# A change to a kernel

A Trainium2 kernel in raw Bass. Each change is traced through the code before it is run; then its result is given, and at the end why.

## The inputs

From the reference program:

~~~python
kernel_name = 'mk_conv_seq_d2_conv_nchw256_r4_1c3e29'
~~~

The reference program's inputs, by name, type and shape:

~~~text
x: float32 [32, 64, 16, 16]
L0_conv_gamma: float32 [64]
L0_conv_beta: float32 [64]
L1_conv_tm1_w: float32 [4, 64, 3, 3]
L1_conv_tm1_b: float32 [4]
L1_conv_tr1_w: float32 [2, 64, 3, 3]
L1_conv_tr1_b: float32 [2]
L1_conv_dcn1_w: float32 [64, 64, 3, 3]
L1_conv_bn1_g: float32 [64]
L1_conv_bn1_b: float32 [64]
L1_conv_tm2_w: float32 [4, 64, 3, 3]
L1_conv_tm2_b: float32 [4]
L1_conv_tr2_w: float32 [2, 64, 3, 3]
L1_conv_tr2_b: float32 [2]
L1_conv_dcn2_w: float32 [64, 64, 3, 3]
L1_conv_bn2_g: float32 [64]
L1_conv_bn2_b: float32 [64]
~~~

## The kernel

This version passes the check below. Parts that the changes do not touch are left out, as marked.

~~~python
from contextlib import ExitStack
import concourse.bass as bass
from concourse import mybir
F32 = mybir.dt.float32
F16 = mybir.dt.float16
U32 = mybir.dt.uint32
ALU = mybir.AluOpType
ACT = mybir.ActivationFunctionType
AX_X = mybir.AxisListType.X
P = 128
B, C, H, W = 32, 64, 16, 16
HW = H * W
PAIRS = B // 2
TAPS = 9
HALVES = HW // P
ROWS_PER_CHUNK = P // W
PH, PW = H + 2, W + 2
OFFS = 6
TILE_COLS = 32
EPS = 1e-5
GROUP = 2
FEATS = 40
TAPS_PER_BLOCK = 3
BLOCKS = TAPS // TAPS_PER_BLOCK
BLOCK_ROWS = TAPS_PER_BLOCK * FEATS
SPOTS = 2 * HALVES * TAPS
COORDS = 2 * SPOTS
HALF_COORDS = COORDS // HALVES
ROUND_TO_EVEN_INT = 1.5 * 2.0 ** 24
ROUND_TO_2_M11 = 1.5 * 2.0 ** 12
PART = 2.0 ** 11
STEPS = 10
UNITS = 2 * TAPS
TAP_PAIRS = 5
BUILD_RING = 3
S_RING = 6
FEAT_OPS = 12
BN_OPS = 8
CONSTS = dict(ident=(0, 128), fold=(128, 256), combine=(256, 292), grid=(292, 292 + 2 * COORDS),
              evens=(436, 444), iota=(444, 508))
CONST_COLS = 508
def units_of(step):
    if step < 8:
        k = 2 * (step // 2)
        return [(2 * step, k, step % 2), (2 * step + 1, k + 1, step % 2)]
    return [(8 + step, TAPS - 1, step % 2)]
def step_of(unit):
    return unit // 2 if unit < 16 else unit - 8
def wait(eng, sem, value):
    if isinstance(value, int) and value <= 0:
        return
    eng.wait_ge(sem, value)
def for_pairs(eng, first, body):
    body(first, 0, 0)
    body(first + 1, 1, 1)
    with eng.Fori(1, PAIRS // 2 - 1) as i:
        body(2 * i + first, 0, None)
        body(2 * i + first + 1, 1, None)
    body(first + PAIRS - 2, 0, PAIRS - 2)
    body(first + PAIRS - 1, 1, PAIRS - 1)
def program(nc, x, consts, consts16, conv_w, conv_b, dcn_w, dcn_w8, vecs, out):
    x_dram = x.rearrange("(t i) c h w -> (i c) t (h w)", i=2)
    out_dram = out.rearrange("(t i) c h w -> (i c) t (h w)", i=2)
    with ExitStack() as ctx:
        def sb(name, shape, dt=F32):
            return ctx.enter_context(nc.sbuf_tensor(name, shape, dt))
        def ps(name, shape, dt=F32):
            return ctx.enter_context(nc.psum_tensor(name, shape, dt))
        def sem(name):
            return ctx.enter_context(nc.semaphore(name))
        xs = sb("xs", [P, PAIRS, HW])
        raw = sb("raw", [P, PAIRS, HW])
        cst = sb("cst", [P, CONST_COLS])
        cst16 = sb("cst16", [P, P + 2 * TAPS_PER_BLOCK * P], F16)
        wc = sb("wc", [P, 2, TAPS, TILE_COLS])
        bc = sb("bc", [P, 2])
        wf = sb("wf", [P, 2, 4, C])
# ... lines 78 to 83 left out
        near = sb("near", [P, COORDS, 2])
        dist = sb("dist", [P, COORDS])
        hat = sb("hat", [P, COORDS, 2])
        corner = sb("corner", [P, SPOTS, 4])
        corner_rest = sb("corner_rest", [P, SPOTS, 4])
        feats = sb("feats", [P, SPOTS, FEATS], F16)
        feat_rows = sb("feat_rows", [P, 2, BLOCKS, 2 * HW], F16)
        pix = sb("pix", [P, 2, HALVES, P])
        S = sb("S", [P, S_RING, 2 * HW])
        U_sb = sb("U_sb", [P, 2, 2 * HW])
        sums = sb("sums", [P, 2, PAIRS])
# ... lines 95 to 113 left out
        build_ps = ps("build_ps", [P, BUILD_RING, 512])
        U_ps = ps("U_ps", [P, 2, 512])
        acc_ps = ps("acc_ps", [P, 512])
        side_ps = ps("side_ps", [P, 2, HW])
        feat_ps = ps("feat_ps", [P, 2, 512], F16)
# ... lines 119 to 122 left out
        evens = cst[:, CONSTS["evens"][0]:CONSTS["evens"][1]]
# ... lines 124 to 131 left out
        cleared = sem("cleared")
# ... lines 133 to 148 left out
        pix_copied = sem("pix_copied")
        feat_step = sem("feat_step")
        feats_turned = sem("feats_turned")
        feats_copied = sem("feats_copied")
        built = sem("built")
        S_by_act = sem("S_by_act")
        S_by_dve = sem("S_by_dve")
        sampled = sem("sampled")
# ... lines 157 to 168 left out
        block = ctx.enter_context(nc.Block())
        @block.sync
        def _(sp):
            for g in range(4):
                sp.dma_start(xs[:, 4 * g:4 * g + 4, :], x_dram[:, 4 * g:4 * g + 4, :]).then_inc(x_in[g], 16)
                if g == 0:
                    sp.dma_start(cst[:, :], consts).then_inc(consts_in, 16)
            sp.dma_start(cst16[:, :], consts16).then_inc(consts_in, 16)
            for j in range(PAIRS // 2):
                sp.wait_ge(rectified, j + 1)
                sp.dma_start(out_dram[:, 2 * j:2 * j + 2, :], raw[:, 2 * j:2 * j + 2, :]).then_inc(stored, 16)
            sp.wait_ge(stored, 16 * (PAIRS // 2))
        @block.gpsimd
        def _(pool):
            pool.memset(wc[:, :, :, :], 0.0).then_inc(cleared, 1)
            pool.memset(wf8[:, :, :], 0.0).then_inc(cleared, 1)
            pool.memset(bc[:, :], 0.0).then_inc(cleared, 1)
            pool.memset(pick[:, :], 0.0).then_inc(cleared, 1)
            pool.memset(xpad[0][:, :, :], 0.0).then_inc(cleared, 1)
            pool.memset(xpad[1][:, :, :], 0.0).then_inc(cleared, 1)
            pool.wait_ge(cleared, 3)
            for i in range(2):
                rows = slice(i * C, (i + 1) * C)
                pool.dma_start(vec[rows, :], vecs).then_inc(weights_in, 16)
                for layer in range(2):
                    pool.dma_start(wc[rows, layer, :, i * OFFS:(i + 1) * OFFS], conv_w[:, layer, :, :]).then_inc(weights_in, 16)
                pool.dma_start(bc[i * OFFS:(i + 1) * OFFS, :], conv_b).then_inc(weights_in, 16)
                pool.dma_start(wf8[rows, :, i * C:(i + 1) * C], dcn_w8).then_inc(weights_in, 16)
            pool.dma_start(wf[:, :, :, :], dcn_w).then_inc(weights_in, 16)
            def flatten(T, parity):
                wait(pool, padded, T + 1)
                wait(pool, pix_turned, T - 1)
                pool.sem_inc(pool_gate, 1)
                pool.tensor_copy(xflat[parity][:, :].rearrange("p (h w) -> p h w", w=W),
                                 xpad[parity][:, 1:H + 1, 1:W + 1]).then_inc(flattened, 1)
            for layer in range(2):
                first = PAIRS * layer
                if layer == 1:
                    pool.wait_ge(padded, PAIRS)
                    for t in range(PAIRS):
                        pool.tensor_scalar(xs[:, t, :], xs[:, t, :], scale0[:, t:t + 1], shift0[:, t:t + 1],
                                           ALU.mult, ALU.add).then_inc(residual, 1)
                flatten(first, 0)
                flatten(first + 1, 1)
                with pool.Fori(1, PAIRS // 2) as i:
                    flatten(2 * i + first, 0)
                    flatten(2 * i + first + 1, 1)
        @block.scalar
        def _(act):
# ... lines 218 to 232 left out
            def pad(T, parity, t, layer):
                wait(act, conv_done, T - 1)
                wait(act, flattened, T - 1)
                inner = xpad[parity][:, 1:H + 1, 1:W + 1]
                if layer == 0:
                    act.activation(inner, xs[:, t, :].rearrange("p (h w) -> p h w", w=W), ACT.Identity,
                                   bias=shift0[:, bass.ds(t, 1)], scale=scale0[:, bass.ds(t, 1)]).then_inc(padded, 1)
                else:
                    act.activation(inner, raw[:, t, :].rearrange("p (h w) -> p h w", w=W), ACT.Relu,
                                   bias=bshift[:, 0:1], scale=bscale[:, 0:1]).then_inc(padded, 1)
            def copy_conv(T, layer):
                wait(act, conv_done, T + 1)
                wait(act, places_done, T)
                act.activation(conv_sb[:, :], side_ps[:, 0, :], ACT.Identity, bias=bc[:, layer:layer + 1]).then_inc(conv_copied, 1)
            def copy_pix(T, parity):
                wait(act, places_done, T + 1)
                wait(act, sampled, STEPS * (T - 1))
                act.activation(pix[:, parity, :, :], side_ps[:, 1, :].rearrange("p (a q) -> p a q", a=HALVES),
                               ACT.Copy).then_inc(pix_copied, 1)
            def rectify(T, step):
                for u, _, _ in units_of(step):
                    if u % 2 == 0:
                        wait(act, built, UNITS * T + u + 1)
                        old = u - S_RING if u >= S_RING else u - S_RING + UNITS
                        wait(act, sampled, STEPS * (T if u >= S_RING else T - 1) + step_of(old) + 1)
                        act.activation(S[:, u % S_RING, :], build_ps[:, u % BUILD_RING, :], ACT.Relu).then_inc(S_by_act, 1)
            def copy_U(T, parity, kp):
                wait(act, sampled, STEPS * T + 2 * kp + 2)
                wait(act, summed, TAP_PAIRS * T + kp - 1)
                g = (parity + kp) % 2
                n = 2 * HW if kp < TAP_PAIRS - 1 else HW
                act.activation(U_sb[:, g, 0:n], U_ps[:, g, 0:n], ACT.Copy).then_inc(U_copied, 1)
            for layer in range(2):
                first = PAIRS * layer
                if layer == 0:
                    act.wait_ge(norm0_ready, 1)
                    act.wait_ge(cleared, 6)
                    act.wait_ge(weights_in, 16 * 11)
                else:
                    act.wait_ge(bn_dve, 5)
# ... lines 273 to 275 left out
                pad(first + 1, 1, 1, layer)
                copy_conv(first, layer)
                copy_pix(first, 0)
                rectify(first, 0)
                def body(T, parity, index):
                    last = index == PAIRS - 1
                    t = T - first
                    for s in range(STEPS):
                        if s < STEPS - 1:
                            rectify(T, s + 1)
                        elif not last:
                            rectify(T + 1, 0)
                        if s % 2 == 1:
                            copy_U(T, parity, s // 2)
                        if s == 1 and not last:
                            copy_conv(T + 1, layer)
                        if s == 2 and not last:
                            copy_pix(T + 1, 1 - parity)
                        if s == 5 and (index is None or index < PAIRS - 2):
                            pad(T + 2, parity, t + 2, layer)
                for_pairs(act, first, body)
            act.wait_ge(bn_dve, BN_OPS + 5)
            act.activation(bsmall[:, 5:6], bsmall[:, 4:5], ACT.Sqrt).then_inc(bn_std, 1)
            act.wait_ge(bn_ready, 2)
            for j in range(PAIRS // 2):
                act.wait_ge(joined, j + 1)
                two = raw[:, 2 * j:2 * j + 2, :]
                act.activation(two, two, ACT.Relu, bias=bshift[:, 1:2]).then_inc(rectified, 1)
        @block.tensor
        def _(pe):
# ... lines 306 to 335 left out
            def conv(T, parity, layer):
                wait(pe, padded, T + 1)
                wait(pe, feat_step, FEAT_OPS * (T - 1) + 1)
                for k in range(TAPS):
                    dy, dx = k // 3, k % 3
                    for g in range(4) if k == TAPS - 1 else (k % 4,):
                        rows = (slice(g * H // 4, (g + 1) * H // 4) if k == TAPS - 1 else slice(0, H))
                        mm = pe.matmul(side_ps[32 * g:32 * g + 32, 0, rows.start * W:rows.stop * W], wc[:, layer, k, :],
                                       xpad[parity][:, rows.start + dy:rows.stop + dy, dx:dx + W],
                                       start=(k < 4), stop=(k == TAPS - 1), skip_group_check=True)
                mm.then_inc(conv_done, 1)
            def places(T):
                wait(pe, conv_copied, T + 1)
                for h in range(HALVES):
                    mm = pe.matmul(side_ps[:, 0, h * HALF_COORDS:(h + 1) * HALF_COORDS],
                                   conv_sb[:, h * P:(h + 1) * P], combine, start=True, stop=True)
                mm.then_inc(places_done, 1)
            def turn_pix(T, parity):
                wait(pe, flattened, T + 1)
                wait(pe, conv_copied, T + 1)
                for h in range(HALVES):
                    mm = pe.transpose(side_ps[:, 1, h * P:(h + 1) * P], xflat[parity][:, h * P:(h + 1) * P], ident)
                mm.then_inc(pix_turned, 1)
            def turn_feats(T, part):
                if part == 0:
                    wait(pe, feat_step, FEAT_OPS * (T + 1))
                wait(pe, feats_copied, 2 * T + part)
                for kb in ((0, 1), (2,))[part]:
                    turn_block(kb)
            def turn_block(kb):
                for h in range(HALVES):
                    for i in range(2):
                        spot = (h * 2 + i) * TAPS + kb * TAPS_PER_BLOCK
                        q = i * HALVES + h
                        mm = pe.transpose(feat_ps[0:BLOCK_ROWS, kb % 2, q * P:(q + 1) * P],
                                          feats[:, spot:spot + TAPS_PER_BLOCK, :].rearrange("p t f -> p (t f)"), ident16)
                if kb > 0:
                    mm.then_inc(feats_turned, 1)
            def build(T, parity, step):
                for u, k, chunk in units_of(step):
                    kb, j = k // TAPS_PER_BLOCK, k % TAPS_PER_BLOCK
                    if u in (0, 12):
                        wait(pe, feats_copied, 2 * T + 1 + u // 12)
                    v = u - BUILD_RING
                    wait(pe, S_by_act if v % 2 == 0 else S_by_dve, TAPS * T + v // 2 + 1)
                    col = P + (2 * j + chunk) * P
                    pe.matmul(build_ps[:, u % BUILD_RING, :], cst16[0:BLOCK_ROWS, col:col + P],
                              feat_rows[0:BLOCK_ROWS, parity, kb, :], start=True, stop=True).then_inc(built, 1)
            def sample(T, parity, step):
                kp, chunk = step // 2, step % 2
                us = units_of(step)
                for u, _, _ in us:
                    wait(pe, S_by_act if u % 2 == 0 else S_by_dve, TAPS * T + u // 2 + 1)
                if step == 0:
                    wait(pe, pix_copied, T + 1)
                if chunk == 0:
                    wait(pe, U_copied, TAP_PAIRS * T + kp - 1)
                g = (parity + kp) % 2
                for i in range(2):
                    for n, (u, _, _) in enumerate(us):
                        tile, half = (n, i) if len(us) == 2 else (i, 0)
                        mm = pe.matmul(U_ps[tile * C:(tile + 1) * C, g, half * HW:(half + 1) * HW],
                                       pix[:, parity, chunk, i * C:(i + 1) * C],
                                       S[:, u % S_RING, i * HW:(i + 1) * HW],
                                       start=(chunk == 0 and half == 0), stop=(chunk == 1 and (half == 1 or len(us) == 1)))
                mm.then_inc(sampled, 1)
            def sum_taps(T, parity, kp, layer):
                wait(pe, U_copied, TAP_PAIRS * T + kp + 1)
# ... lines 404 to 410 left out
                else:
                    mm = pe.matmul(acc_ps[:, 0:HW], wf8[:, layer, :], U_sb[:, g, 0:HW], start=False, stop=True,
                                   skip_group_check=True)
                mm.then_inc(summed, 1)
            for layer in range(2):
                first = PAIRS * layer
                conv(first, 0, layer)
                turn_pix(first, 0)
                places(first)
                turn_feats(first, 0)
                turn_feats(first, 1)
                build(first, 0, 0)
                def body(T, parity, index):
                    last = index == PAIRS - 1
                    for s in range(STEPS):
                        if s < STEPS - 1:
                            build(T, parity, s + 1)
                        elif not last:
                            build(T + 1, 1 - parity, 0)
                        if s == 0 and not last:
                            conv(T + 1, 1 - parity, layer)
                        if s == 2 and not last:
                            turn_pix(T + 1, 1 - parity)
                            places(T + 1)
                        if s == 7 and not last:
                            turn_feats(T + 1, 0)
                        if s == 8 and not last:
                            turn_feats(T + 1, 1)
                        sample(T, parity, s)
                        if s == 0 and index != 0:
                            sum_taps(T - 1, 1 - parity, TAP_PAIRS - 1, layer)
                        if s in (2, 4, 6, 8):
                            sum_taps(T, parity, s // 2 - 1, layer)
                for_pairs(pe, first, body)
                sum_taps(first + PAIRS - 1, 1, TAP_PAIRS - 1, layer)
                pe.wait_ge(bn_dve, BN_OPS * layer + 1)
                pe.matmul(side_ps[:, 1, 0:1], fold, bmv[:, 0:1], start=True, stop=True).then_inc(bn_folded, 1)
                pe.wait_ge(bn_dve, BN_OPS * layer + 4)
                pe.matmul(side_ps[:, 1, 1:2], fold, bsmall[:, 2:3], start=True, stop=True).then_inc(bn_folded, 1)
        @block.vector
        def _(dve):
            for g in range(4):
                dve.wait_ge(x_in[g], 16)
                dve.reduce_sum(sums[:, 0, 4 * g:4 * g + 4], xs[:, 4 * g:4 * g + 4, :], AX_X)
            dve.wait_ge(norms, 1)
            dve.tensor_scalar(rinv[:, :], rinv[:, :], 1e-12, None, ALU.max).then_inc(setup_dve, 1)
            dve.wait_ge(setup_dve, 1)
            dve.reciprocal(rinv[:, :], rinv[:, :]).then_inc(setup_dve, 1)
# ... lines 459 to 470 left out
            dve.scalar_tensor_tensor(out=neg_cos[:, :], in0=neg_cos[:, :], scalar=-1.0, in1=neg_cos[:, :],
                                     op0=ALU.mult, op1=ALU.min).then_inc(setup_dve, 1)
            dve.wait_ge(setup_dve, 6)
            dve.max(top8[:, :], neg_cos[:, :]).then_inc(setup_dve, 1)
            dve.wait_ge(setup_dve, 7)
            dve.max_index(top8_at[:, :], top8[:, :], neg_cos[:, :]).then_inc(setup_dve, 1)
            dve.wait_ge(setup_dve, 8)
            dve.tensor_copy(partner[:, :], top8_at[:, GROUP - 1:GROUP]).then_inc(setup_dve, 1)
            dve.wait_ge(setup_dve, 9)
            dve.wait_ge(cleared, 6)
            for i in range(2):
                rows = slice(i * C, (i + 1) * C)
                dve.tensor_scalar(pick[rows, rows], iota[rows, :], partner[rows, :], None, ALU.is_equal).then_inc(setup_dve, 1)
            dve.wait_ge(gram_step, PAIRS // 2 + 2)
            dve.tensor_tensor(pick_t[:, :], side_ps[:, 1, 0:P], ident, ALU.add).then_inc(setup_dve, 1)
            dve.wait_ge(gram_step, PAIRS // 2 + 3)
            dve.tensor_scalar(gmean[:, :, :], side_ps[:, 0, 0:2 * PAIRS].rearrange("p (a t) -> p a t", a=2),
                              1.0 / (GROUP * HW), None, ALU.mult).then_inc(setup_dve, 1)
            dve.wait_ge(setup_dve, 13)
            dve.tensor_tensor(gvar[:, :], gmean[:, 0, :], gmean[:, 0, :], ALU.mult).then_inc(setup_dve, 1)
# ... lines 491 to 496 left out
            dve.wait_ge(weights_in, 16 * 11)
            dve.tensor_scalar(scale0[:, :], gstd[:, :], vec[:, 0:1], None, ALU.mult).then_inc(setup_dve, 1)
            dve.wait_ge(setup_dve, 17)
            dve.tensor_tensor(shift0[:, :], gmean[:, 0, :], scale0[:, :], ALU.mult).then_inc(setup_dve, 1)
            dve.wait_ge(setup_dve, 18)
            dve.tensor_scalar(shift0[:, :], shift0[:, :], -1.0, vec[:, 1:2], ALU.mult, ALU.add).then_inc(norm0_ready, 1)
            def features(T, ops):
                done = FEAT_OPS * T
                for op in ops:
                    if op > 1:
                        dve.wait_ge(feat_step, done + op - 1)
                    if op == 1:
                        dve.wait_ge(places_done, T + 1)
                        dve.wait_ge(pix_copied, T + 1)
                        ins = dve.tensor_tensor(place[:, :, :],
                                                side_ps[:, 0, 0:COORDS].unsqueeze(2).broadcast_to([P, COORDS, 2]),
                                                grid, ALU.add)
                    elif op == 2:
                        ins = dve.tensor_scalar(place[:, :, :], place[:, :, :], -2.0, float(H), ALU.max, ALU.min)
                    elif op == 3:
                        ins = dve.tensor_scalar(near[:, :, :], place[:, :, :], ROUND_TO_EVEN_INT, -ROUND_TO_EVEN_INT,
                                                ALU.add, ALU.add)
                    elif op == 4:
                        ins = dve.tensor_tensor(dist[:, :], place[:, :, 0], near[:, :, 0], ALU.subtract)
                    elif op == 5:
                        ins = dve.scalar_tensor_tensor(out=hat[:, :, 1], in0=dist[:, :], scalar=-1.0, in1=dist[:, :],
                                                       op0=ALU.mult, op1=ALU.max)
                    elif op == 6:
                        ins = dve.tensor_scalar(hat[:, :, 0], hat[:, :, 1], -1.0, 1.0, ALU.mult, ALU.add)
                    elif op == 7:
                        hats = hat[:, :, :].rearrange("p (t c) e -> p t c e", c=2)
                        ins = dve.tensor_tensor(corner[:, :, :].rearrange("p t (a b) -> p t a b", a=2),
                                                hats[:, :, 0, :].unsqueeze(3).broadcast_to([P, SPOTS, 2, 2]),
                                                hats[:, :, 1, :].unsqueeze(2).broadcast_to([P, SPOTS, 2, 2]), ALU.mult)
                    elif op == 8:
                        wait(dve, feats_turned, 2 * T)
                        ins = dve.tensor_scalar(feats[:, :, 32:36], corner[:, :, :], ROUND_TO_2_M11, -ROUND_TO_2_M11,
                                                ALU.add, ALU.add)
                    elif op == 9:
                        ins = dve.tensor_tensor(corner_rest[:, :, :], corner[:, :, :], feats[:, :, 32:36], ALU.subtract)
                    elif op in (11, 12):
                        spots = slice((op - 11) * SPOTS // 2, (op - 10) * SPOTS // 2)
                        shape = [P, SPOTS // 2, 4, 8]
                        ins = dve.tensor_tensor(
                            feats[:, spots, 0:32].rearrange("p t (a m) -> p t a m", m=8),
                            near[:, :, :].rearrange("p (t c) e -> p t (c e)", c=2)[:, spots, :].unsqueeze(3).broadcast_to(shape),
                            evens.unsqueeze(1).unsqueeze(1).broadcast_to(shape), ALU.not_equal)
                    else:
                        ins = dve.tensor_scalar(feats[:, :, 36:40], corner_rest[:, :, :], PART, None, ALU.mult)
                    ins.then_inc(feat_step, 1)
            def copy_feats(T, parity, part):
                wait(dve, feats_turned, 2 * T + part + 1)
                if part == 0:
                    wait(dve, built, UNITS * (T - 1))
                blocks, n = ((slice(0, 2), 2), (slice(2, 3), 1))[part]
                dve.tensor_copy(feat_rows[0:BLOCK_ROWS, parity, blocks, :], feat_ps[0:BLOCK_ROWS, 0:n, :]).then_inc(feats_copied, 1)
            def rectify(T, step):
                for u, _, _ in units_of(step):
                    if u % 2 == 1:
                        wait(dve, built, UNITS * T + u + 1)
                        old = u - S_RING if u >= S_RING else u - S_RING + UNITS
                        wait(dve, sampled, STEPS * (T if u >= S_RING else T - 1) + step_of(old) + 1)
                        dve.tensor_scalar(S[:, u % S_RING, :], build_ps[:, u % BUILD_RING, :], 0.0, None,
                                          ALU.max).then_inc(S_by_dve, 1)
            def finish(T, parity, t):
                wait(dve, summed, TAP_PAIRS * (T + 1))
                dve.tensor_copy(raw[:, t, :], acc_ps[:, 0:HW]).then_inc(raw_ready, 1)
                dve.bn_stats(bstats[:, t, :], acc_ps[:, 0:HW]).then_inc(raw_ready, 1)
            for layer in range(2):
                first = PAIRS * layer
                features(first, range(1, FEAT_OPS + 1))
                copy_feats(first, 0, 0)
                copy_feats(first, 0, 1)
                rectify(first, 0)
                def body(T, parity, index):
                    last = index == PAIRS - 1
                    for s in range(STEPS):
                        if s < STEPS - 1:
                            rectify(T, s + 1)
                        elif not last:
                            rectify(T + 1, 0)
                        if s == 1 and index != 0:
                            finish(T - 1, 1 - parity, T - 1 - first)
                        if not last:
                            if s == 3:
                                features(T + 1, (1, 2, 3))
                            if s == 4:
                                features(T + 1, (4, 5, 6))
                            if s == 4:
                                features(T + 1, (7, 8, 9, 10))
                            if s in (5, 6):
                                features(T + 1, (6 + s,))
                            if s == 7:
                                copy_feats(T + 1, 1 - parity, 0)
                            if s == 8:
                                copy_feats(T + 1, 1 - parity, 1)
                for_pairs(dve, first, body)
                finish(first + PAIRS - 1, 1, PAIRS - 1)
                dve.wait_ge(raw_ready, 2 * PAIRS * (layer + 1))
                dve.bn_aggr(bmv[:, :], bstats[:, :, :].rearrange("p t s -> p (t s)")).then_inc(bn_dve, 1)
                dve.wait_ge(bn_folded, 2 * layer + 1)
                dve.tensor_scalar(bsmall[:, 0:1], side_ps[:, 1, 0:1], 0.5, None, ALU.mult).then_inc(bn_dve, 1)
                dve.wait_ge(bn_dve, BN_OPS * layer + 2)
                dve.tensor_tensor(bsmall[:, 1:2], bmv[:, 0:1], bsmall[:, 0:1], ALU.subtract).then_inc(bn_dve, 1)
                dve.wait_ge(bn_dve, BN_OPS * layer + 3)
                dve.scalar_tensor_tensor(out=bsmall[:, 2:3], in0=bsmall[:, 1:2], scalar=bsmall[:, 1:2], in1=bmv[:, 1:2],
# ... lines 603 to 621 left out
def shape_constants():
    import numpy as np
    part = np.arange(P)
    c = np.zeros((P, CONST_COLS), np.float32)
    def put(name, a):
        c[:, CONSTS[name][0]:CONSTS[name][1]] = a
# ... lines 628 to 645 left out
    put("grid", grid.reshape(P, -1))
    put("evens", 2.0 * np.arange(8))
    put("iota", np.arange(C))
    c16 = np.zeros((P, P + 2 * TAPS_PER_BLOCK * P), np.float16)
    c16[:, :P] = np.eye(P)
    for j in range(TAPS_PER_BLOCK):
        for chunk in range(HALVES):
            row, col = chunk * ROWS_PER_CHUNK + part // W, part % W
            m = np.zeros((P, P), np.float32)
            for axis, at in enumerate((row, col)):
                for odd in range(2):
                    for n in range(8):
                        m[j * FEATS + axis * 16 + odd * 8 + n] = -2.0 * (at == 2 * n + odd)
            for a in range(2):
                for b in range(2):
                    mine = (row % 2 == a) & (col % 2 == b)
                    m[j * FEATS + 32 + 2 * a + b] = mine
                    m[j * FEATS + 36 + 2 * a + b] = mine / PART
            at = P + (2 * j + chunk) * P
            c16[:, at:at + P] = m
    return c, c16
def kernel(**inputs):
    import numpy as np
    import concourse.bacc as bacc
    from concourse.bass_utils import run_bass_kernel_spmd as run
    a = {name: np.asarray(v) for name, v in inputs.items()}
    consts, consts16 = shape_constants()
    conv_w = np.stack([np.concatenate([a[f"L1_conv_tm{n}_w"], a[f"L1_conv_tr{n}_w"]]).reshape(OFFS, C, TAPS).transpose(1, 2, 0)
                       for n in (1, 2)], axis=1)
    conv_b = np.stack([np.concatenate([a[f"L1_conv_tm{n}_b"], a[f"L1_conv_tr{n}_b"]]) for n in (1, 2)], axis=1)
    taps = [a[f"L1_conv_dcn{n}_w"].reshape(C, C, TAPS).transpose(2, 1, 0) for n in (1, 2)]
    dcn_w = np.stack([w[0:8].reshape(4, 2, C, C).transpose(1, 2, 0, 3).reshape(P, 4, C) for w in taps], axis=1)
    dcn_w8 = np.stack([w[8] for w in taps], axis=1)
    vecs = np.stack([a["L0_conv_gamma"], a["L0_conv_beta"], a["L1_conv_bn1_g"], a["L1_conv_bn1_b"],
                     a["L1_conv_bn2_g"], a["L1_conv_bn2_b"]], axis=1)
    nc = bacc.Bacc("TRN2", target_bir_lowering=False, num_devices=1)
    arrays, args = {}, []
    for name, v in (("x", a["x"]), ("consts", consts), ("consts16", consts16), ("conv_w", conv_w), ("conv_b", conv_b),
                    ("dcn_w", dcn_w), ("dcn_w8", dcn_w8), ("vecs", vecs)):
        v = np.ascontiguousarray(v)
        arrays[f"in_{name}"] = v
        args.append(nc.dram_tensor(f"in_{name}", v.shape, mybir.dt.from_np(v.dtype), kind="ExternalInput").ap())
    args.append(nc.dram_tensor("out_0", (B, C, H, W), F32, kind="ExternalOutput").ap())
    program(nc, *args)
    return run(nc, [arrays], core_ids=[0]).results[0]["out_0"]
~~~

## The check

Each version is built for the chip and then run in the instruction-level simulator with its race detector on. The run must end, and the outputs must be finite and agree with the reference within bounds. A version can fail by a data race, a semaphore race, a deadlock, NaN or inf, wrong values, a read of memory that it has not written, or a refusal by the build. The simulator fills memory that was never written with NaN and refuses most reads of bytes that still belong to an earlier tile. The race detector takes semaphore waits and drains, with what follows from them, as order. Queue order serves between TensorE's matmuls and transposes, except in the row-tile case below; on another engine it does not order a compute instruction's write after an earlier compute instruction's read, whatever the distance. It also counts as data races, when nothing orders them, two engines on one PSUM bank and 32-partition quadrant, reads included; two matmuls from different row tiles of one tiling mode into one bank and quadrant; and two Pool instructions in which different Q7 cores both read or both write the same 16 partitions, the cores being counted from each operand's start partition. A wait on an engine's compute instruction covers its earlier compute instructions. Most reads of SBUF or PSUM bytes last written under another tensor's name are refused, padding included.

## Change 1, to the kernel above

~~~diff
--- before.py
+++ after.py
@@ -19,22 +19,26 @@
 TILE_COLS = 32
 EPS = 1e-5
 GROUP = 2
-FEATS = 40
-TAPS_PER_BLOCK = 3
-BLOCKS = TAPS // TAPS_PER_BLOCK
+ROW_FLAGS, COL_FLAGS, COARSE, REST = slice(0, 16), slice(16, 48), slice(48, 52), slice(52, 56)
+FEATS = 56
+TAPS_PER_BLOCK = 2
+BLOCK_FIRST_TAP = (0, 2, 4, 6, 7)
+BLOCKS = len(BLOCK_FIRST_TAP)
 BLOCK_ROWS = TAPS_PER_BLOCK * FEATS
 SPOTS = 2 * HALVES * TAPS
 COORDS = 2 * SPOTS
 HALF_COORDS = COORDS // HALVES
 ROUND_TO_EVEN_INT = 1.5 * 2.0 ** 24
-ROUND_TO_2_M11 = 1.5 * 2.0 ** 12
+ROUND_TO_2_M12 = 1.5 * 2.0 ** 11
 PART = 2.0 ** 11
 STEPS = 10
 UNITS = 2 * TAPS
 TAP_PAIRS = 5
 BUILD_RING = 3
 S_RING = 6
-FEAT_OPS = 12
+FEAT_OPS = 16
+TURNS = 3
+ACT_SLABS, DVE_SLABS = 10, 8
 BN_OPS = 8
 CONSTS = dict(ident=(0, 128), fold=(128, 256), combine=(256, 292), grid=(292, 292 + 2 * COORDS),
               evens=(436, 444), iota=(444, 508))
@@ -46,6 +50,8 @@
     return [(8 + step, TAPS - 1, step % 2)]
 def step_of(unit):
     return unit // 2 if unit < 16 else unit - 8
+def block_of(tap):
+    return (tap // 2, tap % 2) if tap < TAPS - 1 else (BLOCKS - 1, 1)
 def wait(eng, sem, value):
     if isinstance(value, int) and value <= 0:
         return
@@ -71,7 +77,7 @@
         xs = sb("xs", [P, PAIRS, HW])
         raw = sb("raw", [P, PAIRS, HW])
         cst = sb("cst", [P, CONST_COLS])
-        cst16 = sb("cst16", [P, P + 2 * TAPS_PER_BLOCK * P], F16)
+        cst16 = sb("cst16", [P, P + TAPS_PER_BLOCK * P], F16)
         wc = sb("wc", [P, 2, TAPS, TILE_COLS])
         bc = sb("bc", [P, 2])
         wf = sb("wf", [P, 2, 4, C])
@@ -88,7 +94,10 @@
         corner_rest = sb("corner_rest", [P, SPOTS, 4])
         feats = sb("feats", [P, SPOTS, FEATS], F16)
         feat_rows = sb("feat_rows", [P, 2, BLOCKS, 2 * HW], F16)
-        pix = sb("pix", [P, 2, HALVES, P])
+        row_sign = sb("row_sign", [P, SPOTS, 2])
+        col_flags = sb("col_flags", [P, SPOTS, 16])
+        minus2 = sb("minus2", [P, 1])
+        pix = sb("pix", [P, 2, HALVES + 1, P])
         S = sb("S", [P, S_RING, 2 * HW])
         U_sb = sb("U_sb", [P, 2, 2 * HW])
         sums = sb("sums", [P, 2, PAIRS])
@@ -186,6 +195,7 @@
             pool.memset(pick[:, :], 0.0).then_inc(cleared, 1)
             pool.memset(xpad[0][:, :, :], 0.0).then_inc(cleared, 1)
             pool.memset(xpad[1][:, :, :], 0.0).then_inc(cleared, 1)
+            pool.memset(minus2[:, :], -2.0).then_inc(cleared, 1)
             pool.wait_ge(cleared, 3)
             for i in range(2):
                 rows = slice(i * C, (i + 1) * C)
@@ -247,15 +257,23 @@
             def copy_pix(T, parity):
                 wait(act, places_done, T + 1)
                 wait(act, sampled, STEPS * (T - 1))
-                act.activation(pix[:, parity, :, :], side_ps[:, 1, :].rearrange("p (a q) -> p a q", a=HALVES),
+                act.activation(pix[:, parity, 0:HALVES, :], side_ps[:, 1, :].rearrange("p (a q) -> p a q", a=HALVES),
                                ACT.Copy).then_inc(pix_copied, 1)
+                act.activation(pix[:, parity, HALVES, :], side_ps[:, 1, P:2 * P], ACT.Copy, scale=-1.0).then_inc(pix_copied, 1)
+            def copy_feats(T, parity, turn):
+                wait(act, feats_turned, TURNS * T + turn + 1)
+                if turn == 1:
+                    wait(act, built, TAPS * (T - 1))
+                n = 2 if turn == 1 else 1
+                act.activation(feat_rows[0:BLOCK_ROWS, parity, 2 * turn:2 * turn + n, :], feat_ps[0:BLOCK_ROWS, 0:n, :],
+                               ACT.Copy).then_inc(feats_copied, 1)
             def rectify(T, step):
-                for u, _, _ in units_of(step):
-                    if u % 2 == 0:
-                        wait(act, built, UNITS * T + u + 1)
-                        old = u - S_RING if u >= S_RING else u - S_RING + UNITS
-                        wait(act, sampled, STEPS * (T if u >= S_RING else T - 1) + step_of(old) + 1)
-                        act.activation(S[:, u % S_RING, :], build_ps[:, u % BUILD_RING, :], ACT.Relu).then_inc(S_by_act, 1)
+                u, k, chunk = units_of(step)[0]
+                wait(act, built, TAPS * T + k + 1)
+                old = u - S_RING if u >= S_RING else u - S_RING + UNITS
+                wait(act, sampled, STEPS * (T if u >= S_RING else T - 1) + step_of(old) + 1)
+                act.activation(S[:, u % S_RING, :], build_ps[:, k % BUILD_RING, :], ACT.Relu, bias=minus2[:, :],
+                               scale=1.0 if chunk == 0 else -1.0).then_inc(S_by_act, 1)
             def copy_U(T, parity, kp):
                 wait(act, sampled, STEPS * T + 2 * kp + 2)
                 wait(act, summed, TAP_PAIRS * T + kp - 1)
@@ -266,7 +284,7 @@
                 first = PAIRS * layer
                 if layer == 0:
                     act.wait_ge(norm0_ready, 1)
-                    act.wait_ge(cleared, 6)
+                    act.wait_ge(cleared, 7)
                     act.wait_ge(weights_in, 16 * 11)
                 else:
                     act.wait_ge(bn_dve, 5)
@@ -276,6 +294,8 @@
                 pad(first + 1, 1, 1, layer)
                 copy_conv(first, layer)
                 copy_pix(first, 0)
+                copy_feats(first, 0, 1)
+                copy_feats(first, 0, 2)
                 rectify(first, 0)
                 def body(T, parity, index):
                     last = index == PAIRS - 1
@@ -285,12 +305,16 @@
                             rectify(T, s + 1)
                         elif not last:
                             rectify(T + 1, 0)
+                        if s == 0 and not last:
+                            copy_conv(T + 1, layer)
                         if s % 2 == 1:
                             copy_U(T, parity, s // 2)
                         if s == 1 and not last:
-                            copy_conv(T + 1, layer)
-                        if s == 2 and not last:
                             copy_pix(T + 1, 1 - parity)
+                        if s == 0 and index != 0:
+                            copy_feats(T, parity, 2)
+                        if s == 8 and not last:
+                            copy_feats(T + 1, 1 - parity, 1)
                         if s == 5 and (index is None or index < PAIRS - 2):
                             pad(T + 2, parity, t + 2, layer)
                 for_pairs(act, first, body)
@@ -356,46 +380,49 @@
                 for h in range(HALVES):
                     mm = pe.transpose(side_ps[:, 1, h * P:(h + 1) * P], xflat[parity][:, h * P:(h + 1) * P], ident)
                 mm.then_inc(pix_turned, 1)
-            def turn_feats(T, part):
-                if part == 0:
+            def turn_feats(T, turn):
+                if turn == 0:
                     wait(pe, feat_step, FEAT_OPS * (T + 1))
-                wait(pe, feats_copied, 2 * T + part)
-                for kb in ((0, 1), (2,))[part]:
-                    turn_block(kb)
-            def turn_block(kb):
+                wait(pe, feats_copied, TURNS * T + turn)
+                for n, block in enumerate(((0, 1), (2, 3), (4,))[turn]):
+                    mm = turn_block(n, block)
+                mm.then_inc(feats_turned, 1)
+            def turn_block(n, block):
                 for h in range(HALVES):
                     for i in range(2):
-                        spot = (h * 2 + i) * TAPS + kb * TAPS_PER_BLOCK
+                        spot = (h * 2 + i) * TAPS + BLOCK_FIRST_TAP[block]
                         q = i * HALVES + h
-                        mm = pe.transpose(feat_ps[0:BLOCK_ROWS, kb % 2, q * P:(q + 1) * P],
+                        mm = pe.transpose(feat_ps[0:BLOCK_ROWS, n, q * P:(q + 1) * P],
                                           feats[:, spot:spot + TAPS_PER_BLOCK, :].rearrange("p t f -> p (t f)"), ident16)
-                if kb > 0:
-                    mm.then_inc(feats_turned, 1)
-            def build(T, parity, step):
-                for u, k, chunk in units_of(step):
-                    kb, j = k // TAPS_PER_BLOCK, k % TAPS_PER_BLOCK
-                    if u in (0, 12):
-                        wait(pe, feats_copied, 2 * T + 1 + u // 12)
-                    v = u - BUILD_RING
-                    wait(pe, S_by_act if v % 2 == 0 else S_by_dve, TAPS * T + v // 2 + 1)
-                    col = P + (2 * j + chunk) * P
-                    pe.matmul(build_ps[:, u % BUILD_RING, :], cst16[0:BLOCK_ROWS, col:col + P],
-                              feat_rows[0:BLOCK_ROWS, parity, kb, :], start=True, stop=True).then_inc(built, 1)
+                return mm
+            def build(T, parity, k):
+                block, j = block_of(k)
+                if k in (0, 4, 8):
+                    wait(pe, feats_copied, TURNS * T + k // 4 + 1)
+                old, since = (k - BUILD_RING, T) if k >= BUILD_RING else (k - BUILD_RING + TAPS, T - 1)
+                slabs = min(2 * (old // 2) + 2, ACT_SLABS)
+                if old % 2 == 0:
+                    wait(pe, S_by_act, ACT_SLABS * since + slabs)
+                else:
+                    wait(pe, S_by_dve, DVE_SLABS * since + slabs)
+                pe.matmul(build_ps[:, k % BUILD_RING, :], cst16[0:BLOCK_ROWS, (1 + j) * P:(2 + j) * P],
+                          feat_rows[0:BLOCK_ROWS, parity, block, :], start=True, stop=True).then_inc(built, 1)
             def sample(T, parity, step):
                 kp, chunk = step // 2, step % 2
                 us = units_of(step)
-                for u, _, _ in us:
-                    wait(pe, S_by_act if u % 2 == 0 else S_by_dve, TAPS * T + u // 2 + 1)
+                wait(pe, S_by_act, ACT_SLABS * T + step + 1)
+                if len(us) == 2:
+                    wait(pe, S_by_dve, DVE_SLABS * T + step + 1)
                 if step == 0:
-                    wait(pe, pix_copied, T + 1)
+                    wait(pe, pix_copied, 2 * (T + 1))
                 if chunk == 0:
                     wait(pe, U_copied, TAP_PAIRS * T + kp - 1)
                 g = (parity + kp) % 2
                 for i in range(2):
-                    for n, (u, _, _) in enumerate(us):
+                    for n, (u, k, _) in enumerate(us):
                         tile, half = (n, i) if len(us) == 2 else (i, 0)
                         mm = pe.matmul(U_ps[tile * C:(tile + 1) * C, g, half * HW:(half + 1) * HW],
-                                       pix[:, parity, chunk, i * C:(i + 1) * C],
+                                       pix[:, parity, chunk * (1 + k % 2), i * C:(i + 1) * C],
                                        S[:, u % S_RING, i * HW:(i + 1) * HW],
                                        start=(chunk == 0 and half == 0), stop=(chunk == 1 and (half == 1 or len(us) == 1)))
                 mm.then_inc(sampled, 1)
@@ -417,19 +444,22 @@
                 conv(first, 0, layer)
                 turn_pix(first, 0)
                 places(first)
-                turn_feats(first, 0)
-                turn_feats(first, 1)
+                for turn in range(TURNS):
+                    turn_feats(first, turn)
                 build(first, 0, 0)
+                build(first, 0, 1)
                 def body(T, parity, index):
                     last = index == PAIRS - 1
                     for s in range(STEPS):
-                        if s < STEPS - 1:
-                            build(T, parity, s + 1)
-                        elif not last:
-                            build(T + 1, 1 - parity, 0)
+                        if s + 2 < TAPS:
+                            build(T, parity, s + 2)
+                        elif s + 2 < TAPS + 2 and not last:
+                            build(T + 1, 1 - parity, s + 2 - TAPS)
+                        if s == 0 and index != 0:
+                            turn_feats(T, 2)
                         if s == 0 and not last:
                             conv(T + 1, 1 - parity, layer)
-                        if s == 2 and not last:
+                        if s == 1 and not last:
                             turn_pix(T + 1, 1 - parity)
                             places(T + 1)
                         if s == 7 and not last:
@@ -447,6 +477,7 @@
                 pe.matmul(side_ps[:, 1, 0:1], fold, bmv[:, 0:1], start=True, stop=True).then_inc(bn_folded, 1)
                 pe.wait_ge(bn_dve, BN_OPS * layer + 4)
                 pe.matmul(side_ps[:, 1, 1:2], fold, bsmall[:, 2:3], start=True, stop=True).then_inc(bn_folded, 1)
+        FEATURES_AT = {2: (1, 2, 3), 3: (4, 5, 6, 7), 4: (8, 9, 10, 11, 12), 5: (13, 14), 6: (15, 16)}
         @block.vector
         def _(dve):
             for g in range(4):
@@ -477,7 +508,7 @@
             dve.wait_ge(setup_dve, 8)
             dve.tensor_copy(partner[:, :], top8_at[:, GROUP - 1:GROUP]).then_inc(setup_dve, 1)
             dve.wait_ge(setup_dve, 9)
-            dve.wait_ge(cleared, 6)
+            dve.wait_ge(cleared, 7)
             for i in range(2):
                 rows = slice(i * C, (i + 1) * C)
                 dve.tensor_scalar(pick[rows, rows], iota[rows, :], partner[rows, :], None, ALU.is_equal).then_inc(setup_dve, 1)
@@ -502,12 +533,14 @@
             dve.tensor_scalar(shift0[:, :], shift0[:, :], -1.0, vec[:, 1:2], ALU.mult, ALU.add).then_inc(norm0_ready, 1)
             def features(T, ops):
                 done = FEAT_OPS * T
+                near_yx = near[:, :, :].rearrange("p (t c) e -> p t c e", c=2)
+                hats = hat[:, :, :].rearrange("p (t c) e -> p t c e", c=2)
                 for op in ops:
                     if op > 1:
                         dve.wait_ge(feat_step, done + op - 1)
                     if op == 1:
                         dve.wait_ge(places_done, T + 1)
-                        dve.wait_ge(pix_copied, T + 1)
+                        dve.wait_ge(pix_copied, 2 * (T + 1))
                         ins = dve.tensor_tensor(place[:, :, :],
                                                 side_ps[:, 0, 0:COORDS].unsqueeze(2).broadcast_to([P, COORDS, 2]),
                                                 grid, ALU.add)
@@ -524,40 +557,49 @@
                     elif op == 6:
                         ins = dve.tensor_scalar(hat[:, :, 0], hat[:, :, 1], -1.0, 1.0, ALU.mult, ALU.add)
                     elif op == 7:
-                        hats = hat[:, :, :].rearrange("p (t c) e -> p t c e", c=2)
+                        ins = dve.tensor_scalar(row_sign[:, :, :], near_yx[:, :, 0, :], float(ROWS_PER_CHUNK), 0.5,
+                                                ALU.is_lt, ALU.subtract)
+                    elif op == 8:
+                        ins = dve.tensor_tensor(hats[:, :, 0, :], hats[:, :, 0, :], row_sign[:, :, :], ALU.mult)
+                    elif op == 9:
                         ins = dve.tensor_tensor(corner[:, :, :].rearrange("p t (a b) -> p t a b", a=2),
                                                 hats[:, :, 0, :].unsqueeze(3).broadcast_to([P, SPOTS, 2, 2]),
                                                 hats[:, :, 1, :].unsqueeze(2).broadcast_to([P, SPOTS, 2, 2]), ALU.mult)
-                    elif op == 8:
-                        wait(dve, feats_turned, 2 * T)
-                        ins = dve.tensor_scalar(feats[:, :, 32:36], corner[:, :, :], ROUND_TO_2_M11, -ROUND_TO_2_M11,
+                    elif op == 10:
+                        wait(dve, feats_turned, TURNS * T)
+                        ins = dve.tensor_scalar(feats[:, :, COARSE], corner[:, :, :], ROUND_TO_2_M12, -ROUND_TO_2_M12,
                                                 ALU.add, ALU.add)
-                    elif op == 9:
-                        ins = dve.tensor_tensor(corner_rest[:, :, :], corner[:, :, :], feats[:, :, 32:36], ALU.subtract)
-                    elif op in (11, 12):
-                        spots = slice((op - 11) * SPOTS // 2, (op - 10) * SPOTS // 2)
-                        shape = [P, SPOTS // 2, 4, 8]
-                        ins = dve.tensor_tensor(
-                            feats[:, spots, 0:32].rearrange("p t (a m) -> p t a m", m=8),
-                            near[:, :, :].rearrange("p (t c) e -> p t (c e)", c=2)[:, spots, :].unsqueeze(3).broadcast_to(shape),
-                            evens.unsqueeze(1).unsqueeze(1).broadcast_to(shape), ALU.not_equal)
+                    elif op == 11:
+                        ins = dve.tensor_tensor(corner_rest[:, :, :], corner[:, :, :], feats[:, :, COARSE], ALU.subtract)
+                    elif op == 12:
+                        ins = dve.tensor_scalar(feats[:, :, REST], corner_rest[:, :, :], PART, None, ALU.mult)
+                    elif op in (13, 14):
+                        flags = feats[:, :, ROW_FLAGS] if op == 13 else col_flags[:, :, :]
+                        ins = dve.tensor_tensor(flags.rearrange("p t (e m) -> p t e m", m=8),
+                                                near_yx[:, :, op - 13, :].unsqueeze(3).broadcast_to([P, SPOTS, 2, 8]),
+                                                evens.unsqueeze(1).unsqueeze(1).broadcast_to([P, SPOTS, 2, 8]), ALU.is_equal)
                     else:
-                        ins = dve.tensor_scalar(feats[:, :, 36:40], corner_rest[:, :, :], PART, None, ALU.mult)
+                        a = op - 15
+                        ins = dve.tensor_tensor(feats[:, :, 16 + 16 * a:32 + 16 * a], col_flags[:, :, :],
+                                                row_sign[:, :, a:a + 1].broadcast_to([P, SPOTS, 16]), ALU.mult)
                     ins.then_inc(feat_step, 1)
-            def copy_feats(T, parity, part):
-                wait(dve, feats_turned, 2 * T + part + 1)
-                if part == 0:
-                    wait(dve, built, UNITS * (T - 1))
-                blocks, n = ((slice(0, 2), 2), (slice(2, 3), 1))[part]
-                dve.tensor_copy(feat_rows[0:BLOCK_ROWS, parity, blocks, :], feat_ps[0:BLOCK_ROWS, 0:n, :]).then_inc(feats_copied, 1)
+            def copy_feats(T, parity):
+                wait(dve, feats_turned, TURNS * T + 1)
+                wait(dve, built, TAPS * (T - 1))
+                dve.tensor_copy(feat_rows[0:BLOCK_ROWS, parity, 0:2, :], feat_ps[0:BLOCK_ROWS, :, :]).then_inc(feats_copied, 1)
             def rectify(T, step):
-                for u, _, _ in units_of(step):
-                    if u % 2 == 1:
-                        wait(dve, built, UNITS * T + u + 1)
-                        old = u - S_RING if u >= S_RING else u - S_RING + UNITS
-                        wait(dve, sampled, STEPS * (T if u >= S_RING else T - 1) + step_of(old) + 1)
-                        dve.tensor_scalar(S[:, u % S_RING, :], build_ps[:, u % BUILD_RING, :], 0.0, None,
-                                          ALU.max).then_inc(S_by_dve, 1)
+                if step >= DVE_SLABS:
+                    return
+                u, k, chunk = units_of(step)[1]
+                wait(dve, built, TAPS * T + k + 1)
+                old = u - S_RING if u >= S_RING else u - S_RING + UNITS
+                wait(dve, sampled, STEPS * (T if u >= S_RING else T - 1) + step_of(old) + 1)
+                if chunk == 0:
+                    dve.tensor_scalar(S[:, u % S_RING, :], build_ps[:, k % BUILD_RING, :], -2.0, 0.0,
+                                      ALU.add, ALU.max).then_inc(S_by_dve, 1)
+                else:
+                    dve.tensor_scalar(S[:, u % S_RING, :], build_ps[:, k % BUILD_RING, :], 2.0, 0.0,
+                                      ALU.add, ALU.min).then_inc(S_by_dve, 1)
             def finish(T, parity, t):
                 wait(dve, summed, TAP_PAIRS * (T + 1))
                 dve.tensor_copy(raw[:, t, :], acc_ps[:, 0:HW]).then_inc(raw_ready, 1)
@@ -565,8 +607,7 @@
             for layer in range(2):
                 first = PAIRS * layer
                 features(first, range(1, FEAT_OPS + 1))
-                copy_feats(first, 0, 0)
-                copy_feats(first, 0, 1)
+                copy_feats(first, 0)
                 rectify(first, 0)
                 def body(T, parity, index):
                     last = index == PAIRS - 1
@@ -578,18 +619,10 @@
                         if s == 1 and index != 0:
                             finish(T - 1, 1 - parity, T - 1 - first)
                         if not last:
-                            if s == 3:
-                                features(T + 1, (1, 2, 3))
-                            if s == 4:
-                                features(T + 1, (4, 5, 6))
-                            if s == 4:
-                                features(T + 1, (7, 8, 9, 10))
-                            if s in (5, 6):
-                                features(T + 1, (6 + s,))
+                            if s in FEATURES_AT:
+                                features(T + 1, FEATURES_AT[s])
                             if s == 7:
-                                copy_feats(T + 1, 1 - parity, 0)
-                            if s == 8:
-                                copy_feats(T + 1, 1 - parity, 1)
+                                copy_feats(T + 1, 1 - parity)
                 for_pairs(dve, first, body)
                 finish(first + PAIRS - 1, 1, PAIRS - 1)
                 dve.wait_ge(raw_ready, 2 * PAIRS * (layer + 1))
@@ -646,23 +679,21 @@
     put("grid", grid.reshape(P, -1))
     put("evens", 2.0 * np.arange(8))
     put("iota", np.arange(C))
-    c16 = np.zeros((P, P + 2 * TAPS_PER_BLOCK * P), np.float16)
+    c16 = np.zeros((P, P + TAPS_PER_BLOCK * P), np.float16)
     c16[:, :P] = np.eye(P)
+    row, col = part // W, part % W
     for j in range(TAPS_PER_BLOCK):
-        for chunk in range(HALVES):
-            row, col = chunk * ROWS_PER_CHUNK + part // W, part % W
-            m = np.zeros((P, P), np.float32)
-            for axis, at in enumerate((row, col)):
-                for odd in range(2):
-                    for n in range(8):
-                        m[j * FEATS + axis * 16 + odd * 8 + n] = -2.0 * (at == 2 * n + odd)
-            for a in range(2):
-                for b in range(2):
-                    mine = (row % 2 == a) & (col % 2 == b)
-                    m[j * FEATS + 32 + 2 * a + b] = mine
-                    m[j * FEATS + 36 + 2 * a + b] = mine / PART
-            at = P + (2 * j + chunk) * P
-            c16[:, at:at + P] = m
+        m = np.zeros((FEATS, P), np.float32)
+        for a in range(2):
+            for n in range(8):
+                m[ROW_FLAGS.start + 8 * a + n] = (row == (2 * n + a) % ROWS_PER_CHUNK) * (1 if 2 * n + a < ROWS_PER_CHUNK else -1)
+            for b in range(2):
+                mine = (row % 2 == a) & (col % 2 == b)
+                for n in range(8):
+                    m[COL_FLAGS.start + 16 * a + 8 * b + n] = 2 * ((row % 2 == a) & (col == 2 * n + b))
+                m[COARSE.start + 2 * a + b] = 2 * mine
+                m[REST.start + 2 * a + b] = mine * 2 / PART
+        c16[j * FEATS:(j + 1) * FEATS, (1 + j) * P:(2 + j) * P] = m
     return c, c16
 def kernel(**inputs):
     import numpy as np
~~~

### Trace

1. Hunks, in diff order.
- Constants: `FEATS = 56`, two taps per block, `BLOCK_FIRST_TAP = (0, 2, 4, 6, 7)`, 16 feature ops, 3 turns, 10 and 8 slabs.
- `block_of`; `cst16` narrowed; `row_sign`, `col_flags`, `minus2` new; `pix` gets a third plane.
- Pool: seventh `cleared` increment; two waits become 7.
- ACT: second `copy_pix` copy, `copy_feats` turns 1 and 2, `rectify` for even taps with bias and scale, `copy_conv` at s=0, `copy_pix` at s=1.
- PE: three turns, one `build` per tap, `sample` counts, schedule.
- DVE: ops 7 to 16, `copy_feats` turn 0, `rectify` for odd taps, `FEATURES_AT`.
- `c16` rebuilt.

2. Shapes. `feats` is 36 x 56; two adjacent taps rearrange to 112 rows, contiguous. Block 4 starts at tap 7, so tap 8 is its second: `(BLOCKS - 1, 1)`. `cst16` has 128 + 256 columns; `(1 + j) * P` to `(2 + j) * P` fits j = 0, 1. `feat_ps` is 2 x 512 x 2 bytes, one bank; the PSUM tensors take 3 + 2 + 1 + 1 + 1 = 8 banks, unchanged. `feat_rows` grows to 10 KiB; no SBUF concern.

3. Are the values right? `row_sign` is +0.5 when the even row `near` is below 8, else -0.5; `near + e` falls in the same half. The row flag arrives as +1 or -1 at the matching local row (`(2n + a) % 8`). The column flag is ±0.5 times matrix 2; the corner is ±0.5 w times 2. All three use parity a, so signs agree. A chunk-0 hit gives 2 + w, and `Relu(x - 2)` gives w. One match gives at most 1 + w - 2 ≤ 0; the other half is negative. For chunk 1, `scale=-1.0` gives Relu(-x - 2). DVE gives `min(x + 2, 0)`, the negative of w, multiplied by plane `chunk * (1 + k % 2)` = 2, which holds `scale=-1.0` pixels. ACT's k is even and selects plane 1. Signs close.

4. fp16 precision. 1.5 * 2^11 lies where the fp32 spacing is 2^-12. Coarse is at most 0.5 = 2^11 units, exact in eleven bits. The rest is at most 2^-13, times 2^11 at most 0.25, weighted 2/2^11. Computing 2 + w loses about 1e-7. No fault.

5. Feature-op order. Every op above 1 waits `done + op - 1`, so op 8 in place, op 9 on `hats`, op 11 on `COARSE`, and ops 15 and 16 on `col_flags` see finished writes. Can op 7 of T+1 overwrite `row_sign` while op 16 of T reads it? Op 2 of T+1 waits 16(T+1) + 1, which covers op 16 of T. `FEATURES_AT` covers 1 to 16 once. Op 10 waits `TURNS * T`: all turns of T-1 have read `feats`, including turn 2.

6. The build ring. `units_of` gives even taps to ACT and odd taps to DVE, both chunks; tap 8's steps 8 and 9 go to ACT as units 16 and 17. Each `build_ps` bank thus has one reader engine per fill. `build` k=3 needs old=0: ACT 10T + 2, steps 0 and 1. k=4: old=1, DVE 8T + 2. k=8: old=5, DVE 8T + 6. k=0 of T+1: old=6, ACT 10T + 8. k=1: old=7, DVE 8T + 8. k=2: old=8, ACT 10(T-1) + 10. All cover the last read of the bank. For T=0 the values are -2, 0 and 0, skipped.

7. S ring. Unit 17 uses slot 5 and waits for unit 11 (step 5); unit 5 of the next pair waits for `step_of(17)` = 9. The writer of slot 5 changes engine, but `sample` waited for the earlier writer before `sampled`. `sample` waits ACT 10T + step + 1, and DVE 8T + step + 1 only for two-unit steps. Counts agree with one slab per step.

8. Turns and the single `feat_ps` bank. Turn n waits `feats_copied` 3T + n, and each copy waits `feats_turned` 3T + n + 1. DVE copies turn 0, ACT turns 1 and 2, strictly alternating with PE. Two engines increment `feats_copied`; can their order vary? Turn 1's ACT copy needs PE's turn 1, which waited for DVE's copy, so no. The Trainium skill calls simultaneous access to one bank and quadrant by two engines a collision; the chain excludes it.

9. `feat_rows` reuse. DVE and ACT turn 1 wait `built` 9(T-1), ending all builds of T-2, the previous user of that parity. ACT's turn 2 follows its own turn-1 wait. Builds k=0, 4, 8 wait 3T + 1, 3T + 2, 3T + 3, matching taps 0-3, 4-7, 8.

10. `side_ps`, another shared bank. PE s=0: `conv(T+1)` waits op 1 of T, which waited `pix_copied` 2(T+1), so both ACT copies and the DVE read are over. ACT `copy_conv` reads after `conv_done`. PE s=1: `turn_pix` and `places` wait `conv_copied` T+2. ACT `copy_pix` follows `places_done`; DVE op 1 waits for both copies. `pix` overwrite waits `sampled` 10T, so pair T-1 is finished.

11. Deadlock, prologue: PE turn 0, DVE copy, turn 1, ACT copy, turn 2, ACT copy, builds 0 and 1, rectify. ACT reaches `copy_feats` after `copy_pix`, which DVE's op 1 needs first; no cycle. Rectify step 0 on DVE wants `built` 9T + 2, supplied by the second prologue build.

12. Deadlock, middle trip. PE s=0: build 2 (old T-1 slabs), turn 2 (ACT turn-1 copy made at s=8 of T-1), `conv`. ACT s=0: rectify step 1, `copy_conv`, turn-2 copy; all their inputs precede `sample(T, 0)`. ACT s=1 waits `sampled` 10T + 2 before `copy_pix`; PE s=1 places need only `conv_copied`, and sample 1 needs DVE's s=0 slab. DVE's op 1 at s=2 therefore ends. PE s=7 turn 0 needs features finished at DVE s=6, whose rectify 7 needs sample 4. PE s=8 turn 1 needs the DVE copy at s=7. Progress holds.

13. Edges. Index 0 skips the s=0 turn and copy on both engines; index None passes `!= 0` on both; index 15 still runs turn 2 for itself and skips the next pair. T=16 continues the counts without gap.

14. Operands. `minus2` is filled by Pool before ACT's `cleared` 7. `Copy` with an immediate scale and `Relu` with a [P,1] bias fit the skill's func(scale * in + bias). Op 13's pattern has three free dims, and `feats` writes are fp16 in SBUF. ACT and DVE write no fp16 to PSUM. The left-out PE setup lines might hold another `cleared` wait; nothing printed depends on it.

15. Weighing. No fault was found. The riskiest access is the split reading of `feat_ps` by DVE and ACT, closed by `wait(pe, feats_copied, TURNS * T + turn)`. The next is the reuse of `build_ps`, closed by the slab counts in `build`. The remaining doubt is numeric or a builder rule. The forecast is a pass.

Verdict before the run: it passes the check (chance of passing: 83 in 100).

### Result

The version deadlocked.

~~~text
DeadlockException: Deadlock detected!
simulate(): machine quiescent with 6 timeline(s) still parked — deadlock:
  Core 0: ACT waits for PE, PE waits for ACT.
  The program has branches, so an instruction said to be still to come may never run.
  Core 0: ACT is stuck at I-293 (EventSemaphore, just before kernel.py:282): sampled (Sem130) is 7 and must be >= 8. PE I-1515 (Matmult, kernel.py:424) would add 1, but comes 15 instructions after I-1498, where PE is stuck; 112 more instructions would add to it.
  Core 0: PE is stuck at I-1498 (EventSemaphore, just before kernel.py:408): feats_copied (Sem126) is 3 and must be >= 4. ACT I-299 (Activation, kernel.py:268) would add 1, but comes 4 instructions after I-293, where ACT is stuck; 32 more instructions would add to it.
  Core 0: SP is stuck at I-59 (DMACopy, kernel.py:188): rectified (Sem141) is 0 and must be >= 1. ACT I-1250 (Activation, kernel.py:327) would add 1, but comes 505 instructions after I-293, where ACT is stuck; 7 more instructions would add to it.
  Core 0: DVE is stuck at I-3546 (TensorCopy, kernel.py:589): feats_turned (Sem125) is 3 and must be >= 4. PE I-1509 (Matmult, kernel.py:395) would add 1, but comes 10 instructions after I-1498, where PE is stuck; 32 more instructions would add to it.
  Core 0: PL is stuck at I-121 (EventSemaphore, just before kernel.py:212): padded (Sem116) is 3 and must be >= 4. ACT I-344 (Activation, kernel.py:248) would add 1, but comes 34 instructions after I-293, where ACT is stuck; 8 more instructions would add to it.
~~~

## Trying a fix

PE is parked in the `build` wait for `feats_copied` 4 with 3 counted: T = 1, k = 0, since 3 * 1 + 0 + 1 = 4. In `body`, change 1 lets `build(T + 1, 1 - parity, s + 2 - TAPS)` run at s = 7, before `turn_feats(T + 1, 0)` of that same s. DVE's turn-0 copy, the one that would add the count, waits for `feats_turned` 4, which only that later turn supplies. ACT's wait for `sampled` 8 is `copy_U` with kp = 3, behind the unreached `sample(0, ..., 7)`; Pool and SP follow. Before the change this build stood at s = 9, after the turns. The repair must issue turn 0 ahead of the first build. Moving it first within s = 7 keeps the two-tap lead; turning at s = 6 would wait for feature ops of DVE's s = 6 earlier than needed. Turn 1 at s = 8 and turn 2 at s = 0 already precede builds 4 and 8.

~~~diff
--- before.py
+++ after.py
@@ -452,4 +452,6 @@
                     last = index == PAIRS - 1
                     for s in range(STEPS):
+                        if s == 7 and not last:
+                            turn_feats(T + 1, 0)
                         if s + 2 < TAPS:
                             build(T, parity, s + 2)
@@ -463,6 +465,4 @@
                             turn_pix(T + 1, 1 - parity)
                             places(T + 1)
-                        if s == 7 and not last:
-                            turn_feats(T + 1, 0)
                         if s == 8 and not last:
                             turn_feats(T + 1, 1)
~~~

Turn 0 needs `feat_step` 16(T + 2) from DVE's s = 6, whose rectify 7 needs only tap 7, built at s = 5, and sample 4. DVE then copies at its s = 7, and build 0 proceeds without `sample(T, 7)`; its slab wait needs ACT's step 7, issued at s = 6. Counts, buffers and space stay as they were. The remaining risk is a race or wrong value that the early deadlock hid in the loop or in layer 1. Chance of passing: 88 in 100.

The patched version passed the check.

The run confirms that moving turn 0 ahead of `build(T + 1, 1 - parity, 0)` closes the deadlock, and the check found no second fault behind it; the patched version was not run on a chip. The patch cures the fault and keeps the two-tap lead. `sample(T, parity, 7)` stands behind DVE's turn-0 copy, because the build ahead of it waits for that copy. Issuing that build after the sample of s = 7 is another place, not run.

## Why change 1 failed

The deciding rule comes from the code: an engine issues its queue in program order, so a wait must not depend on an increment that only a later instruction of that queue sets going. Here the cycle runs from PE through DVE's copy back to PE. The headline "ACT waits for PE, PE waits for ACT" follows the next listed increments, not this nearer cycle. A chip would hang too: no schedule satisfies the wait.

The trace in hindsight. Step 12 went wrong. It says "PE s=7 turn 0 needs features finished at DVE s=6" and "PE s=8 turn 1 needs the DVE copy at s=7", then "Progress holds." The two dependences are real, but the conclusion is false. It took the turn as the first PE item at s=7 and never put `build(T + 1, 1 - parity, s + 2 - TAPS)` into that trip, although it listed the build first at s=0.

Step 9 had the right count, tap 0 waiting for 3T + 1, but did not ask where in PE's program that wait sits. Step 11 covers only the prologue, where all turns precede build 0. Step 8's alternation holds as far as it goes, but it leaves out `build` as a waiter on the same semaphore. Step 15's "No fault was found" falls with step 12. The patched version passes with the counts and buffers of these steps unchanged, so the order within s=7 was the fault.

To carry over. When a change makes an engine run a stage further ahead, write out that engine's own instruction order for the trip that crosses into the next iteration. Check that each wait's increment does not depend on something later in the same queue.
